# A change to a kernel

A Trainium2 kernel in raw Bass. Each change is traced through the code before it is run; then its result is given, and at the end why.

## The inputs

From the reference program:

~~~python
kernel_name = 'mk_gnn_resnorm_d2_gnn_r8_a703b8'
~~~

The reference program's inputs, by name, type and shape:

~~~text
x: float32 [6250, 160]
src: int32 [200000]
dst: int32 [200000]
edge_attr_16: float32 [200000, 16]
edge_attr_32: float32 [200000, 32]
edge_attr_4: float32 [200000, 4]
node_vec1: float32 [6250, 1]
L0_gnn_W1: float32 [64, 8, 64]
L0_gnn_W2: float32 [32, 8, 64]
L0_gnn_W3: float32 [64, 8, 32]
L0_gnn_W4: float32 [32, 8, 32]
L0_gnn_Wm: float32 [160, 160]
L0_gnn_bm: float32 [160]
L0_gnn_Wu: float32 [320, 160]
L0_gnn_bu: float32 [160]
L1_gnn_Wfc1: float32 [16, 64]
L1_gnn_Wfc2: float32 [64, 192]
L1_gnn_Wsc0: float32 [64, 64]
L1_gnn_Wsc1: float32 [32, 32]
L1_gnn_Wl1_0: float32 [64, 64]
L1_gnn_Wl1_1: float32 [32, 32]
L1_gnn_Wl2_s: float32 [96, 64]
L1_gnn_Wl2_v: float32 [96, 32]
L1_gnn_Wa: float32 [96, 1]
~~~

## The kernel

This version passes the check below. Parts that the changes do not touch are left out, as marked.

~~~python
import concourse.bass as bass
from concourse import mybir
from contextlib import ExitStack
import numpy as np
fp32 = mybir.dt.float32
bf16 = mybir.dt.bfloat16
i32 = mybir.dt.int32
ALU = mybir.AluOpType
ACT = mybir.ActivationFunctionType
AX = mybir.AxisListType
P = 128
N_NODES = 6250
# ... lines 13 to 15 left out
TILES = 1568
# ... lines 17 to 25 left out
VW = 8
EP = 16
EPOCHS = TILES // EP
MASK_PARTS = 4
MASK_TILES = EP // MASK_PARTS
BLOCKS = -(-TILES // P)
SRC_BUCKETS = -(-N_NODES // P)
GROUP_ROWS = 512
GROUP_UNROLL = 16
GROUP_ROUNDS = -(-((N_EDGES + SRC_BUCKETS * (GROUP_ROWS - 1)) // GROUP_ROWS) // GROUP_UNROLL)
GROUPS_MAX = GROUP_ROUNDS * GROUP_UNROLL
TRASH = GROUPS_MAX * GROUP_ROWS
MSG = 162
# ... lines 39 to 47 stand in the diff
LAST_QUAD = N_EDGES // QUAD_EDGES
NODE_BUCKETS = -(-N_NODES // 32)
# ... lines 50 to 52 left out
class Grouping:
    def __init__(self, name, shift, by_tile):
        self.name, self.shift, self.by_tile = name, shift, by_tile
        self.width = 1 << shift
        self.buckets = -(-N_NODES // self.width)
        self.step = SPAN // self.width
        self.tiles = -(-N_EDGES // P)
        self.tile_cols = -(-(self.tiles + ROUND) // P)
        most = self.tiles + self.buckets // self.step if by_tile else self.buckets + N_EDGES // P
        self.visits = -(-most // ROUND) * ROUND
        self.cols = -(-self.visits // P)
class Rank:
# ... lines 65 to 70 left out
def alloc_rank(ctx, nc, g, banks, counts_only, stage="", beside=None, room=None):
    R = Rank()
    def sb(n, s, d=fp32):
        return ctx.enter_context(nc.sbuf_tensor(f"{stage}{g.name}_{n}", s, d))
    def sem(n):
        return nc.alloc_semaphore(name=f"{stage}{g.name}_{n}")
    R.digits = beside.digits if beside else sb("digits", [P, 2, TILES], bf16)
    R.onehot_hi = sb("onehot_hi", [P, 2, GROUPS, HI], bf16)
    R.onehot_lo = sb("onehot_lo", [P, 2, GROUPS, LO], bf16)
    R.by_group = sb("by_group", [P, Q, LO])
    R.small = sb("small", [P, 16, LO]) if room is None else room(16 * LO).rearrange("p (a l) -> p a l", l=LO)
    R.small_i = sb("small_i", [P, 2, LO], i32)
    row = P * g.tile_cols if g.by_tile else g.buckets
    R.vb_row = sb("vb_row", [P, row + 1])
    R.s_row = sb("s_row", [P, g.buckets])
    R.ds_row = sb("ds_row", [P, row])
    R.mask = sb("mask", [P, row])
    R.junk = sb("junk", [P, row])
    R.ones = sb("ones", [P, row])
    R.vtab = sb("vtab", [P, 4, g.cols])
    R.vtab_i = sb("vtab_i", [P, g.cols], i32)
    if not counts_only:
        R.digit_i = beside.digit_i if beside else sb("digit_i", [P, TILES], i32)
        R.hi_t = sb("hi_t", [P, Q, P], bf16)
        R.hi_t32 = sb("hi_t32", [P, Q, P])
        R.earlier = sb("earlier", [P, GROUPS, P], bf16)
        R.count = sb("count", [P, Q, 4, LO]) if room is None else room(Q * 4 * LO).rearrange("p (q g l) -> p q g l", q=Q, g=4)
        R.fresh = sb("fresh", [P, Q, 4, LO]) if room is None else room(Q * 4 * LO).rearrange("p (q g l) -> p q g l", q=Q, g=4)
        R.picked = sb("picked", [P, GROUPS, LO]) if room is None else room(GROUPS * LO).rearrange("p (g l) -> p g l", l=LO)
        R.pos_f = sb("pos_f", [P, TILES]) if room is None else room(TILES)
        R.ps_t, R.ps_eq, R.ps_g, R.ps_h, R.ps_s = banks
    if g.by_tile:
        R.tile_last = sb("tile_last", [P, g.tile_cols])
        R.last_row = sb("last_row", [P, row + 1])
        R.steps_i = sb("steps_i", [P, row], i32)
    R.s_onehot_ready = sem("onehot_ready")
    R.s_onehot_counted = sem("onehot_counted")
    R.s_counted = sem("counted")
    R.s_sums_ready = sem("sums_ready")
    R.s_sums_done = sem("sums_done")
    R.s_hi_t_ps = sem("hi_t_ps")
    R.s_hi_t_ready = sem("hi_t_ready")
    R.s_eq_ps = sem("eq_ps")
    R.s_earlier_ready = sem("earlier_ready")
    R.s_hist_ps = sem("hist_ps")
    R.s_count_ready = sem("count_ready")
    R.s_rank_ps = sem("rank_ps")
    R.s_rank_read = sem("rank_read")
    R.s_dve = sem("dve")
    R.s_digits = sem("digits")
    R.s_tables_ready = sem("tables_ready")
    R.s_tables_out = sem("tables_out")
    R.s_rows_in = sem("rows_in")
    R.s_visits_ready = sem("visits_ready")
    R.s_visits_out = sem("visits_out")
# ... lines 126 to 137 left out
        last = nc.vector.tensor_tensor(
            tile[:, par, :, :], R.digits[:, d, bass.ds(step * GROUPS, GROUPS)].unsqueeze(2).broadcast_to([P, GROUPS, size]),
            C["iota"][:, 0:size].unsqueeze(1).broadcast_to([P, GROUPS, size]), ALU.is_equal)
# ... lines 141 to 143 left out
def rank_counts(nc, R, par, start, stop):
    for q in range(Q):
        hi, lo = (tile[:, par, 4 * q:4 * q + 4, :].rearrange("p g k -> p (g k)") for tile in (R.onehot_hi, R.onehot_lo))
        last = nc.tensor.matmul(R.ps_h[:, q, :, :], hi, lo, start=start and q == 0, stop=stop and q == Q - 1)
    return last
def rank_vector(nc, dve, g, R, C, node, s_node, rounds, counting=True, placing=True):
    done = [0]
    def link(ins):
        done[0] += 1
        ins.then_inc(R.s_dve, 1)
        dve.wait_ge(R.s_dve, done[0])
# ... lines 155 to 166 left out
    small = R.small
# ... lines 168 to 198 left out
    def places():
        first = done[0]
        per_step = 2
        for par in range(2):
            onehots(par, par).then_inc(R.s_onehot_ready, 1)
        def place(step, par):
            base = step * per_step + first
            dve.wait_ge(R.s_hist_ps, step + 1)
            nc.vector.tensor_tensor(R.fresh[:, :, :, :], R.ps_h[:, :, :, :], own, ALU.mult).then_inc(R.s_dve, 1)
            dve.wait_ge(R.s_rank_ps, step + 1)
            nc.vector.tensor_tensor(R.picked[:, :, :], R.ps_g[:, :, :], R.onehot_lo[:, par, :, :], ALU.mult).then_inc(R.s_dve, 1)
            dve.wait_ge(R.s_dve, base + 1)
            nc.vector.tensor_tensor(R.count[:, :, :, :], R.count[:, :, :, :], R.fresh[:, :, :, :], ALU.add).then_inc(R.s_count_ready, 1)
            dve.wait_ge(R.s_dve, base + 2)
            nc.vector.tensor_reduce(R.pos_f[:, bass.ds(step * GROUPS, GROUPS)], R.picked[:, :, :], AX.X, ALU.add).then_inc(R.s_rank_read, 1)
        with dve.Fori(0, STEPS // 2 - 1) as t:
            for par in range(2):
                place(t * 2 + par, par)
                onehots(t * 2 + par + 2, par).then_inc(R.s_onehot_ready, 1)
        for par in range(2):
            place(STEPS - 2 + par, par)
        done[0] = first + per_step * STEPS
# ... lines 221 to 223 left out
        link(nc.vector.tensor_tensor_reduce(out=R.junk[:, 0:n], in0=R.mask[:, 0:n], in1=values, scale=1.0, scalar=0.0,
                                            op0=ALU.mult, op1=ALU.add, accum_out=out))
    def visits_by_tile():
        tiles = P * g.tile_cols
        vb, ds = R.vb_row[:, 0:tiles], R.ds_row[:, :]
# ... lines 229 to 273 left out
        link(nc.vector.tensor_tensor_reduce(out=R.junk[:, :], in0=R.mask[:, :], in1=ones, scale=1.0, scalar=0.0,
                                            op0=ALU.mult, op1=ALU.add, accum_out=R.vtab[:, 0, c:c + 1]))
        link(nc.vector.tensor_tensor_reduce(out=R.junk[:, :], in0=R.mask[:, :], in1=R.ds_row[:, :], scale=1.0, scalar=0.0,
                                            op0=ALU.mult, op1=ALU.add, accum_out=R.vtab[:, 1, c:c + 1]))
# ... lines 278 to 281 left out
def rank_tensor(nc, pe, g, R, C, counting=True, placing=True):
# ... lines 283 to 330 left out
    def places():
        for par in range(2):
            step(par, par, par == 0)
        with pe.Fori(1, STEPS // 2) as t:
            for par in range(2):
                step(t * 2 + par, par, False)
    if placing:
        places()
def rank_scalar(nc, act, g, R, C, D, placing=True):
# ... lines 340 to 348 left out
    def places():
        for s in range(2):
            step(s, s == 0)
        with act.Fori(1, STEPS // 2) as t:
            for par in range(2):
                step(t * 2 + par, False)
# ... lines 355 to 380 left out
def rank_constants(groupings):
    k = np.arange(P)
    gp, hi = k // 32, k % 32
    out = {
        "iota": np.tile(np.arange(P, dtype=np.float32), (P, 1)),
# ... lines 386 to 407 left out
class Scatter:
    def __init__(self, ctx, nc, s_begun, name, width, at):
        self.name, self.width = name, width
        self.stage = at.rearrange("p (r k w) -> p r k w", r=2, k=CHUNK)
        self.place = ctx.enter_context(nc.sbuf_tensor(f"{name}_place", [P, 2, CHUNK], i32))
        self.s_in = [nc.alloc_semaphore(name=f"{name}_in{r}") for r in range(2)]
        self.s_out = [nc.alloc_semaphore(name=f"{name}_out{r}") for r in range(2)]
        self.s_begun = s_begun
        self.s_staged = nc.alloc_semaphore(name=f"{name}_staged")
def load_attributes(engine, S, parts, t, r, size=CHUNK):
    for dram, at in parts:
# ... lines 419 to 433 left out
        at = bass.ds(c * CHUNK, CHUNK)
# ... lines 435 to 450 left out
def load_rank_constants(nc, ctx, sem, A, ident, ident16, iota, first, stage=""):
    G0, G1 = A["groupings"]
    def sb(n, s, d=fp32):
        return ctx.enter_context(nc.sbuf_tensor(stage + n, s, d))
# ... lines 455 to 479 left out
def gnn_kernel(nc, A, out, scratch):
# ... lines 481 to 493 left out
    with outer:
# ... lines 495 to 498 left out
        def sem_in(ctx, stage=""):
            return lambda n: ctx.enter_context(nc.semaphore(stage + n))
        sb = sb_in(outer)
# ... lines 502 to 504 left out
        s_begun = sem_in(outer)("begun")
        ident = sb("ident", [P, P])
        ident16 = sb("ident16", [P, P], bf16)
        iota = sb("iota", [P, P])
# ... lines 509 to 524 left out
        with nc.cleanup_on_exit(), ExitStack() as ctx:
# ... lines 526 to 528 left out
            C, load_constants, make_constants = load_rank_constants(nc, ctx, sem, A, ident, ident16, iota, True)
            rel_row = sb("rel_row", [P, 2, EP * P], mybir.dt.uint8)
# ... lines 531 to 537 stand in the diff
            xw = sb("xw", [P, 2, D0])
            w_xy = sb("w_xy", [P, 768])
            w_z = sb("w_z", [2 * NV, 768])
            xz = sb("xz", [2 * NV, P])
            nat = sb("nat", [P, EP, 4 * 32])
# ... lines 543 to 546 left out
            stage = sb("stage", [P, 2, EP, MSG])
# ... lines 548 to 561 left out
            def load_attributes(sp, n):
                for q in range(4):
                    sp.dma_start(nat[32 * q:32 * q + 32, :, :], attributes[:, bass.ds(n * EP, EP), :]).then_inc(s_nat, 16)
            def load_rows(sp, n, r):
                flat = rel_rows[bass.ds(n * EP, EP), :].rearrange("(o t) e -> o (t e)", o=1)
                sp.dma_start(rel_row[:, r, :], flat.broadcast_to([P, EP * P])).then_inc(s_rows[r], 16)
            def fill(engine, k, s_done=s_filled):
                row = engine.value_load(fill_i[0:1, k:k + 1], min_val=0, max_val=(GROUPS_MAX - 1) * GROUP_ROWS)
                engine.dma_start(msgs[bass.ds(row, GROUP_ROWS), :].rearrange("(p h j) w -> p h (j w)", p=P, h=2),
                                 zeros[:, :].unsqueeze(1).broadcast_to([P, 2, 2 * MSG])).then_inc(s_done, 16)
# ... lines 572 to 591 left out
            def keep(r, bank, at, size, c, b, factor):
                nc.scalar.activation(by_node[:, r, c, b], bank[:, at:at + size].rearrange("p (b c) -> p c b", b=8), ACT.Copy, scale=factor).then_inc(s_ev, 1)
# ... lines 594 to 605 left out
            def pick(n, r):
                at = neg_at[:, bass.ds(n * EP, EP)].unsqueeze(2).broadcast_to([P, EP, VW])
                offset = iota[:, 0:VW].unsqueeze(1).broadcast_to([P, EP, VW])
                nc.vector.scalar_tensor_tensor(sel[:, r, :].rearrange("p (k v) -> p k v", v=VW), at, node_no[:, 0:1], offset,
                                               ALU.add, ALU.is_equal).then_inc(s_sel, 1)
            with ExitStack() as pro:
# ... lines 612 to 618 left out
                local_t = sb("local_t", [P, BLOCKS, P], bf16)
                in_t = sb("in_t", [P, 3, BLOCKS, P], bf16)
# ... lines 621 to 628 stand in the diff
                before = sb("before", [P, P])
                first_i = sb("first_i", [1, TILES], i32)
                first_f = sb("first_f", [1, EPOCHS, EP])
                neg_f = first_f
                base_f = sb("base_f", [1, EPOCHS])
                small = sb("small", [P, 8, SRC_BUCKETS])
                small_i = sb("small_i", [P, 2, SRC_BUCKETS], i32)
                fill_i = sb("fill_i", [1, SRC_BUCKETS], i32)
# ... lines 637 to 639 left out
                end_col = sb("end_col", [SRC_BUCKETS, 1])
                group_f = spent[0:1, GROUPS_MAX:3 * GROUPS_MAX].rearrange("o (a n) -> o a n", a=2)
                ps_x = ps("ps_x", [P, 4, 512])
# ... lines 643 to 652 left out
                s_bucket_ps, s_local_ps, s_bucket, s_local = (sem(n) for n in ("bucket_ps", "local_ps", "bucket", "local"))
                s_rel, s_rel_u8 = sem("rel"), sem("rel_u8")
                s_base, s_neg, s_neg_ps, s_neg_at = (sem(n) for n in ("base", "neg", "neg_ps", "neg_at"))
                s_small, s_sums_ps, s_ends = (sem(n) for n in ("small", "sums_ps", "ends"))
                s_off, s_eq, s_run, s_took = (sem(n) for n in ("off", "eq", "run", "took"))
                s_end_ps, s_end, s_past, s_group_ps, s_group = (sem(n) for n in ("end_ps", "end", "past", "group_ps", "group"))
                with nc.Block() as block:
                    @block.sync
                    def _(sp):
# ... lines 662 to 668 left out
                        sp.dma_start(before[:, :], A["before"]).then_inc(s_made, 16)
# ... lines 670 to 713 left out
                    def _(dve):
                        nc.vector.memset(w_z[NV:2 * NV, :], 0.0).then_inc(s_zero, 1)
                        nc.vector.memset(xz[NV:2 * NV, :], 0.0).then_inc(s_zero, 1)
                        nc.vector.memset(ones16[:, :], 1.0).then_inc(s_made, 16)
                        nc.vector.memset(one[:, :], 1.0).then_inc(s_made, 16)
                        nc.vector.memset(all_ones[:, :], 1.0).then_inc(s_made, 16)
                        nc.vector.memset(pos_f[:, 0:TILES - PAD_TILES], 0.0).then_inc(s_made, 16)
# ... lines 721 to 735 left out
                        nc.vector.scalar_tensor_tensor(rel[:, :, :], dst_t[:, :, :], float(N_NODES - 1), first[:, :].unsqueeze(2).broadcast_to([P, BLOCKS, P]),
                                                       ALU.min, ALU.subtract).then_inc(s_rel, 1)
                        done = [0]
                        def link(ins):
                            done[0] += 1
                            ins.then_inc(s_small, 1)
                            dve.wait_ge(s_small, done[0])
                        dve.wait_ge(s_counted, SRC_BUCKETS)
                        link(nc.vector.tensor_copy(small[:, 0, :], ps_n[:, 0:SRC_BUCKETS]))
                        dve.wait_ge(s_sums_ps, 1)
                        link(nc.vector.tensor_copy(small[:, 1:3, :], ps_n[:, 64:64 + 2 * SRC_BUCKETS].rearrange("p (a k) -> p a k", a=2)))
# ... lines 747 to 749 left out
                        link(nc.vector.tensor_scalar(small[:, 4, :], small_i[:, 1, :], 1.0, None, ALU.max))
# ... lines 751 to 757 stand in the diff
                        dve.wait_ge(s_bucket, 1)
# ... lines 759 to 777 stand in the diff
                            if u:
                                take(u - 1)
                            if u == UNITS:
# ... lines 781 to 785 left out
                        nc.vector.tensor_copy(end_col[:, :], ps_n[0:SRC_BUCKETS, 200:201]).then_inc(s_end, 1)
                        dve.wait_ge(s_end, 1)
                        nc.vector.tensor_scalar(past[0:SRC_BUCKETS, :], group_no[0:SRC_BUCKETS, :], end_col[:, 0:1], None, ALU.is_ge).then_inc(s_past, 1)
                        nc.vector.tensor_scalar(group_f[0:1, 1, :], group_no[0:1, :], small[0:1, 5, SRC_BUCKETS - 1:SRC_BUCKETS], None, ALU.is_ge).then_inc(s_group, 1)
                        nc.vector.tensor_scalar(small[0:1, 7, 1:2], small[0:1, 5, SRC_BUCKETS - 1:SRC_BUCKETS], -1.0, None, ALU.add).then_inc(s_group, 1)
# ... lines 791 to 798 left out
                        nc.vector.tensor_scalar(small[0:1, 7, 2:3], small[0:1, 5, SRC_BUCKETS - 1:SRC_BUCKETS], float(GROUP_UNROLL - 1), None, ALU.add).then_inc(s_group, 1)
# ... lines 800 to 804 left out
                    def _(act):
                        act.wait_ge(s_bucket_ps, 1)
                        nc.scalar.copy(bucket[:, :], ps_x[:, :, :].rearrange("p a b -> p (a b)")[:, 0:TILES]).then_inc(s_bucket, 1)
# ... lines 808 to 810 left out
                        def find(c):
                            if c:
# ... lines 813 to 819 stand in the diff
                            find(c)
                        act.wait_ge(s_local_ps, 1)
                        nc.scalar.copy(loc[:, :], ps_x[:, :, :].rearrange("p a b -> p (a b)")[:, 0:TILES]).then_inc(s_local, 1)
# ... lines 823 to 827 left out
                        def node_offsets(c):
                            act.wait_ge(s_neg_ps, c + 1)
                            nc.scalar.copy(neg_at[:, c * SPANC:(c + 1) * SPANC], ps_w[:, 0:SPANC]).then_inc(s_neg_at, 1)
# ... lines 831 to 860 left out
                    def _(pe):
# ... lines 862 to 865 left out
                        for b in range(BLOCKS):
                            cols, rows = rows_of(bucket_t, b)
# ... lines 868 to 879 left out
                        for b in range(BLOCKS):
                            cols, rows = rows_of(local_t, b)
# ... lines 882 to 885 left out
                        nc.tensor.matmul(ps_n[:, 64 + SRC_BUCKETS:64 + 2 * SRC_BUCKETS], before[:, :], small[:, 0, :], start=True, stop=True).then_inc(s_sums_ps, 1)
# ... lines 887 to 894 left out
                        nc.tensor.matmul(ps_n[0:SRC_BUCKETS, 200:201], small[0:1, 5, :], one[0:1, :], start=True, stop=True).then_inc(s_end_ps, 1)
# ... lines 896 to 907 left out
                        for c in range(1, SPANS):
                            node_offsets(c)
                        pe.wait_ge(s_past, 1)
                        nc.tensor.matmul(ps_n[0:1, 0:GROUPS_MAX], one[0:SRC_BUCKETS, :], past[0:SRC_BUCKETS, :], start=True, stop=True).then_inc(s_group_ps, 1)
            with ExitStack() as main:
                sb, ps = sb_in(main), ps_in(main)
# ... lines 914 to 921 stand in the diff
                ps_m = [ps(f"ps_m{b}", [P, 512]) for b in range(4)]
# ... lines 923 to 930 stand in the diff
                BANKS = len(ps_m)
                ps_xt = ps_m[0][:, 2 * D0:2 * D0 + P]
                ps_xz = ps_m[1][0:NV, 2 * D0:2 * D0 + P]
                PAIRS0 = EP // 2
# ... lines 935 to 952 left out
                with nc.Block(no_gpsimd_drain=True) as block:
                    @block.sync
                    def _(sp):
# ... lines 956 to 968 left out
                        for flat, tile, s_free, s_in in ((A["src"], nat, s_flip, s_src_q), (A["dst"], flipped, s_mask, s_dst_q)):
                            flat = flat.rearrange("p t -> (p t)")
                            to = quads(tile)
                            sp.wait_ge(s_free, EPOCHS)
                            sp.dma_start(to[:, 0:QB, :], flat[0:QB * P * QUAD_EDGES].rearrange("(b p e) -> p b e", p=P, e=QUAD_EDGES)).then_inc(s_in, 16)
                            sp.dma_start(to[0:QR, QB, :], flat[QB * P * QUAD_EDGES:].rearrange("(p e) -> p e", e=QUAD_EDGES)).then_inc(s_in, 16)
                        sp.wait_ge(s_filled, 16 * (SRC_BUCKETS - len(FILLS_POOL)))
                    @block.gpsimd
                    def _(pool):
                        def scatter(t, r, first=False, last=False):
                            n = t * 2 + r
                            if not first:
                                pool.wait_ge(s_out[r], t * (16 * EP))
                                pool.sem_inc(s_begun, 1)
                            pool.wait_ge(s_place, n + 1)
                            pool.wait_ge(s_loc, n + 1)
                            for g in range(PAIRS0):
# ... lines 986 to 992 left out
                                pool.sem_inc(s_begun, 1)
# ... lines 994 to 996 left out
                        pool.wait_ge(s_filled, 16 * (SRC_BUCKETS - len(FILLS_POOL)))
# ... lines 998 to 1000 left out
                        with pool.Fori(1, EPOCHS // 2 - 1) as t:
                            for r in range(2):
                                scatter(t, r)
                        for r in range(2):
                            scatter(EPOCHS // 2 - 1, r, last=r == 1)
                        for r in range(2):
                            pool.wait_ge(s_out[r], 16 * EP * (EPOCHS // 2))
                    @block.vector
                    def _(dve):
# ... lines 1010 to 1058 stand in the diff
                            if not first:
                                dve.wait_ge(s_mask, n)
# ... lines 1061 to 1066 left out
                            for part in range(MASK_PARTS):
                                cols = slice(part * MASK_TILES * P, (part + 1) * MASK_TILES * P)
                                for half in range(2):
                                    last = nc.vector.scalar_tensor_tensor(turned[:, r, half, cols], rel_row[:, r, cols], quarter[:, half:half + 1], flat[:, cols],
                                                                          ALU.is_equal, ALU.mult)
                            last.then_inc(s_mask, 1)
                        def products(t, r):
                            n = t * 2 + r
                            for c, ready in ((S_, 6), (X_, YEV), (slice(NV + NS, D0), YEV)):
# ... lines 1076 to 1081 left out
                        def quad_tables():
                            links = [0]
                            def link(ins):
                                links[0] += 1
                                ins.then_inc(s_quad, 1)
                                dve.wait_ge(s_quad, links[0])
# ... lines 1088 to 1090 left out
                            dve.wait_ge(s_attr, EPOCHS * 3)
# ... lines 1092 to 1140 left out
                            nc.vector.tensor_scalar(split_q[:, 1, :], ps_at[:, 0:QUADS], row_no[:, 0:1], None, ALU.is_gt)
                        for r in range(2):
# ... lines 1143 to 1163 stand in the diff
                    def _(act):
                        def turn_xt():
# ... lines 1166 to 1170 left out
                            act.wait_ge(s_attr, n * 3 - 3)
                            keep_first(r, ps_y)
# ... lines 1173 to 1191 stand in the diff
                                turn_xt()
                            if g == 1 and ahead:
                                turn_xz()
                            nc.scalar.copy(stage[:, r, 2 * g:2 * g + 2, 0:D0], ps_m[g % BANKS][:, 0:2 * D0].rearrange("p (k c) -> p k c", k=2)).then_inc(s_mev, 1)
                        def epoch(t, r, counted, first=False, last=False, span=None):
                            n = t * 2 + r
                            if not first:
                                act.wait_ge(s_out[r], t * (16 * EP))
                            nc.scalar.copy(stage[:, r, :, D0 + 1], loc[:, bass.ds(n * EP, EP)]).then_inc(s_loc, 1)
                            if counted is not None:
                                act.wait_ge(s_kept, counted)
                            nc.scalar.copy(place[:, r, :], pos_f[:, bass.ds(n * EP, EP)]).then_inc(s_place, 1)
# ... lines 1204 to 1210 stand in the diff
                                message(n, r, g, not last)
# ... lines 1212 to 1235 stand in the diff
                                act.wait_ge(s_quad_ps, c * (QB + 1) + b + 1)
                                nc.scalar.copy(table[:, b * P:b * P + rows, :].rearrange("p j v -> p v j"),
                                               ps_m[b][:, :].rearrange("p (v j) -> p v j", v=QUAD)[:, :, 0:rows]).then_inc(s_tabs, 1)
                    @block.tensor
                    def _(pe):
# ... lines 1241 to 1267 left out
                        def epoch(t, r, ahead=True):
                            n = t * 2 + r
                            for g in range(4):
                                messages(t, r, g, ahead)
                            if ahead:
                                step_a(n + 2)
                            for g in range(4, PAIRS0):
                                messages(t, r, g, ahead)
                            if ahead:
                                step_bc(n + 2)
# ... lines 1278 to 1474 left out
                def link(ins):
                    done[0] += 1
                    ins.then_inc(s_dve, 1)
                    dve.wait_ge(s_dve, done[0])
# ... lines 1479 to 1846 left out
        with ExitStack() as ctx:
# ... lines 1848 to 1864 left out
            def cols(i):
                return slice(i * P, i * P + P)
            with nc.Block() as block:
# ... lines 1868 to 1911 left out
                def _(act):
# ... lines 1913 to 1922 left out
                    def scaled(i):
# ... lines 1924 to 1926 left out
                        nc.scalar.activation(out_fs[:, i % FB, :, :], ps_fs[i % TB][:, 0:2 * D0].rearrange("p (c d) -> p c d", c=2), ACT.Copy,
                                             scale=vec[:, i:i + 1]).then_inc(s_fs, 1)
# ... lines 1929 to 1970 left out
        def edge_records(ctx, sem):
# ... lines 1972 to 2004 left out
            s_run = sem("run")
# ... lines 2006 to 2057 left out
            def vector(dve):
# ... lines 2059 to 2099 left out
                def running(k, par, at, first=False):
                    if at == 0 and not first:
                        dve.wait_ge(s_st[par], (k - par) * (STORED // 2))
                    if at % 2 == 0:
                        dve.wait_ge(s_m, k * PAIRS + at // 2 + 1)
                    no = k * BATCH1 + at
                    before = run[:, par, at - 1, :] if at else run[:, 1 - par, BATCH1 - 1, :]
                    if not (first and k == 0 and at == 0):
                        dve.wait_ge(s_run, no)
                    v = at % 2
                    nc.vector.scalar_tensor_tensor(run[:, par, at, :], before, same[:, bass.ds(no, 1)],
                                                   ps_m[:, at // 2 % 2, v * W1_:(v + 1) * W1_], ALU.mult, ALU.add).then_inc(s_run, 1)
# ... lines 2112 to 2192 left out
            def tensor(pe):
# ... lines 2194 to 2241 left out
                def batch(t, h, first=0, last=0):
                    k, before = t * AHEAD + h, (h - 1) % AHEAD
# ... lines 2244 to 2299 left out
            s_last = sem("last")
# ... lines 2301 to 2950 left out
def kernel(**inputs):
# ... lines 2952 to 2957 left out
    cols = _vectors_by_component(32)
# ... lines 2959 to 3010 left out
    S = {"rec0": scratch("rec0", (SLOTS, 34)), "rec1": scratch("rec1", (SLOTS, 22)), "f": scratch("f", (NODE_ROWS, 160)),
         "base": scratch("base", (NODE_ROWS, 160)), "sums": scratch("sums", (G1.visits, P, 161)), "tables0": tables(G0), "tables1": tables(G1)}
# ... lines 3013 to 3019 left out
~~~

## The check

Each version is built for the chip and then run in the instruction-level simulator with its race detector on. The run must end, and the outputs must be finite and agree with the reference within bounds. A version can fail by a data race, a semaphore race, a deadlock, NaN or inf, wrong values, a read of memory that it has not written, or a refusal by the build. The simulator fills memory that was never written with NaN and refuses most reads of bytes that still belong to an earlier tile.

## Change 1, to the kernel above

~~~diff
--- before.py
+++ after.py
@@ -39,9 +39,27 @@
 PAD_TILES = TILES - N_EDGES // P
 SPANS = 7
 SPANC = TILES // SPANS
-SPAN_PAIRS = SPANC // (2 * EP)
-UNITS = SRC_BUCKETS // SPAN_PAIRS
-FIRST_UNITS = (UNITS + 1) // 2
+UNITS = 7
+class SpanRank:
+    def __init__(self, pairs, start, next_pairs, before):
+        self.pairs, self.start = pairs, start
+        self.units = -(-SRC_BUCKETS // pairs)
+        self.first_units = (self.units + 1) // 2
+        self.cols = next_pairs * 2 * EP
+        self.offset = before - start * self.units
+    def halves(self, r):
+        return range(0, self.first_units) if r == 0 else range(self.first_units, self.units)
+    def before(self, t):
+        return t * self.units + self.offset
+FIRST_PAIRS, SECOND_PAIRS, SPAN_PAIRS = 3, 4, 7
+FIRSTC = FIRST_PAIRS * 2 * EP
+RANK0 = SpanRank(FIRST_PAIRS, 0, SECOND_PAIRS, 0)
+RANK1 = SpanRank(SECOND_PAIRS, FIRST_PAIRS, SPAN_PAIRS, FIRST_PAIRS * RANK0.units)
+RANK2 = SpanRank(SPAN_PAIRS, FIRST_PAIRS + SECOND_PAIRS, SPAN_PAIRS, FIRST_PAIRS * RANK0.units + SECOND_PAIRS * RANK1.units)
+LAST_START = EPOCHS // 2 - SPAN_PAIRS
+RANK_COLS = max(R.pairs * R.units for R in (RANK0, RANK1, RANK2))
+EQ_HALF = max(R.first_units * R.cols for R in (RANK0, RANK1, RANK2))
+EQ_COLS = EQ_HALF + max((R.units - R.first_units) * R.cols for R in (RANK0, RANK1, RANK2))
 QUAD = 4
 QUADS = TILES // QUAD
 QUAD_EDGES = QUAD * P
@@ -531,7 +549,7 @@
             pos_f = sb("pos_f", [P, TILES])
             loc = sb("loc", [P, TILES], bf16)
             bucket = sb("bucket", [P, TILES], bf16)
-            next_place = sb("next_place", [P, SRC_BUCKETS])
+            next_place = sb("next_place", [P, RANK_COLS])
             base_i = sb("base_i", [1, EPOCHS], i32)
             neg_at = sb("neg_at", [P, TILES + 2 * EP], bf16)
             zeros = sb("zeros", [P, 2 * MSG])
@@ -621,8 +639,8 @@
                 rel = sb("rel", [P, BLOCKS, P], mybir.dt.uint8)
                 first = sb("first", [P, BLOCKS])
                 rel_u8 = sb("rel_u8", [P, BLOCKS, P], mybir.dt.uint8)
-                off = sb("off", [P, UNITS, SPANC], bf16)
-                eq = sb("eq", [P, SRC_BUCKETS, SPANC], bf16)
+                off = sb("off", [P, UNITS, FIRSTC], bf16)
+                eq = sb("eq", [P, SRC_BUCKETS, FIRSTC], bf16)
                 ones16 = sb("ones16", [P, SPANC], bf16)
                 one = sb("one", [P, 1])
                 all_ones = sb("all_ones", [P, P])
@@ -751,7 +769,8 @@
                         link(nc.vector.tensor_tensor_scan(small[:, 5, :], ones16[:, 0:SRC_BUCKETS], small[:, 4, :], 0.0, ALU.mult, ALU.add))
                         link(nc.vector.tensor_tensor(small[:, 6, :], small[:, 5, :], small[:, 4, :], ALU.subtract))
                         link(nc.vector.scalar_tensor_tensor(small[:, 6, :], small[:, 6, :], float(GROUP_ROWS), small[:, 2, :], ALU.mult, ALU.add))
-                        link(nc.vector.tensor_scalar(next_place[:, :], small[:, 6, :], -1.0, None, ALU.add))
+                        link(nc.vector.memset(next_place[:, SRC_BUCKETS:], 0.0))
+                        link(nc.vector.tensor_scalar(next_place[:, 0:SRC_BUCKETS], small[:, 6, :], -1.0, None, ALU.add))
                         link(nc.vector.tensor_scalar(small[0:1, 7, :], small[0:1, 5, :], float(GROUP_ROWS), -float(GROUP_ROWS), ALU.mult, ALU.add))
                         nc.vector.tensor_copy(fill_i[:, :], small[0:1, 7, :]).then_inc(s_ends, 1)
                         dve.wait_ge(s_made, 16 * 9)
@@ -759,19 +778,19 @@
                         dve.wait_ge(s_local, 1)
                         bits = eq[:, :, :].bitcast(mybir.dt.uint16)
                         def running(u):
-                            return ps_x[:, u % 4 // 2, u % 2 * 256:u % 2 * 256 + SPANC]
+                            return ps_x[:, u % 4 // 2, u % 2 * 256:u % 2 * 256 + FIRSTC]
                         def count(u):
                             if u >= 4:
                                 dve.wait_ge(s_took, 2 * (u - 4) + 2)
                             if u % UNITS == 0:
                                 dve.wait_ge(s_eq, u // UNITS + 1)
-                            nc.vector.tensor_tensor_scan(running(u), ones16[:, :], eq[:, u, :], next_place[:, u:u + 1], ALU.mult, ALU.add).then_inc(s_run, 1)
+                            nc.vector.tensor_tensor_scan(running(u), ones16[:, 0:FIRSTC], eq[:, u, :], next_place[:, u:u + 1], ALU.mult, ALU.add).then_inc(s_run, 1)
                         def take(u):
                             dve.wait_ge(s_run, u + 1)
                             if u:
                                 dve.wait_ge(s_took, 2 * u - 1)
-                            nc.vector.copy_predicated(pos_f[:, 0:SPANC], bits[:, u, :], running(u)).then_inc(s_took, 1)
-                            nc.vector.tensor_copy(next_place[:, u:u + 1], running(u)[:, SPANC - 1:SPANC]).then_inc(s_took, 1)
+                            nc.vector.copy_predicated(pos_f[:, 0:FIRSTC], bits[:, u, :], running(u)).then_inc(s_took, 1)
+                            nc.vector.tensor_copy(next_place[:, u:u + 1], running(u)[:, FIRSTC - 1:FIRSTC]).then_inc(s_took, 1)
                         for u in range(SRC_BUCKETS + 1):
                             if u < SRC_BUCKETS:
                                 count(u)
@@ -813,7 +832,7 @@
                                 act.wait_ge(s_eq, c)
                             for u in range(UNITS):
                                 k = c * UNITS + u
-                                nc.scalar.activation(off[:, u, :], bucket[:, 0:SPANC], ACT.Abs, bias=iota[:, k:k + 1], scale=-1.0).then_inc(s_off, 1)
+                                nc.scalar.activation(off[:, u, :], bucket[:, 0:FIRSTC], ACT.Abs, bias=iota[:, k:k + 1], scale=-1.0).then_inc(s_off, 1)
                             act.wait_ge(s_off, (c + 1) * UNITS)
                             nc.scalar.activation(eq[:, c * UNITS:(c + 1) * UNITS, :], off[:, :, :], ACT.Relu, bias=1.0, scale=-1.0).then_inc(s_eq, 1)
                         for c in range(2):
@@ -914,8 +933,7 @@
                 by_attr = sb("by_attr", [P, 2, EP, D0, 2])
                 flipped = sb("flipped", [P, EP * 4, 32])
                 turned = sb("turned", [P, 2, 2, EP * P])
-                eq = sb("eq2", [P, UNITS, SPANC], bf16)
-                off = sb("off2", [P, FIRST_UNITS, SPANC], bf16)
+                eq = sb("eq2", [P, EQ_COLS], bf16)
                 found = sb("found", [P, SPANC])
                 place = sb("place", [P, 2, EP], i32)
                 ps_y = [ps(f"ps_y{b}", [P, 512]) for b in range(3)]
@@ -923,8 +941,9 @@
                 ps_at = ps("ps_at", [P, 512])
                 s_ones, s_eq, s_run, s_took, s_next = (sem(n) for n in ("ones2", "eq2", "run2", "took2", "next2"))
                 s_fresh, s_kept, s_off = sem("fresh2"), sem("kept2"), sem("off2")
-                def unit_parts(r):
-                    return range(0, FIRST_UNITS) if r == 0 else range(FIRST_UNITS, UNITS)
+                def eq_of(R, r):
+                    n = len(R.halves(r)) * R.cols
+                    return eq[:, r * EQ_HALF:r * EQ_HALF + n].rearrange("p (u c) -> p u c", c=R.cols)
                 s_mask, s_flip, s_attr = sem("mask"), sem("flip"), sem("attr")
                 s_msg, s_mev, s_loc, s_place = sem("msg"), sem("mev"), sem("loc"), sem("place")
                 s_out = [sem(f"out{r}") for r in range(2)]
@@ -1010,49 +1029,50 @@
                         dve.wait_ge(s_set, 64)
                         ps_one = ps_at[:, 0:1]
                         ps_run = ps_at[:, 512 - 2 * SPANC:512].rearrange("p (a c) -> p a c", a=2)
-                        bits = eq[:, :, :].bitcast(mybir.dt.uint16)
                         nc.vector.memset(ps_one, 1.0).then_inc(s_ones, 1)
                         nc.vector.memset(found[:, :], 0.0).then_inc(s_ones, 1)
                         dve.wait_ge(s_ones, 2)
-                        def places(t, at, key, fresh, s, lo, hi):
+                        def places(R, t, at, key, fresh, s, r):
+                            lo, hi = R.halves(r).start, R.halves(r).stop
+                            eq_r, before = eq_of(R, r), R.before(t)
+                            bits = eq_r.bitcast(mybir.dt.uint16)
+                            first = isinstance(t, int) and t == 0
                             def count(i):
-                                if i == 0 and at is not None:
-                                    dve.wait_ge(s_took, t * UNITS)
-                                    dve.wait_ge(s_next, t * UNITS)
+                                if i == 0 and not first:
+                                    dve.wait_ge(s_took, before)
+                                    dve.wait_ge(s_next, before)
                                     dve.wait_ge(s_kept, t)
-                                elif i > 1 or (i and at is not None):
-                                    dve.wait_ge(s_took, t * UNITS + (i - 1))
-                                    dve.wait_ge(s_next, t * UNITS + (i - 1))
-                                if i in (0, FIRST_UNITS):
+                                elif i > 1 or (i and not first):
+                                    dve.wait_ge(s_took, before + (i - 1))
+                                    dve.wait_ge(s_next, before + (i - 1))
+                                if i in (0, R.first_units):
                                     dve.wait_ge(s_eq, t * 2 + (1 if i == 0 else 2))
-                                nc.vector.tensor_tensor_scan(ps_run[:, i % 2, :], ps_one.broadcast_to([P, SPANC]), eq[:, i, :],
+                                nc.vector.tensor_tensor_scan(ps_run[:, i % 2, 0:R.cols], ps_one.broadcast_to([P, R.cols]), eq_r[:, i - lo, :],
                                                              next_place[:, bass.ds(key + i, 1)], ALU.mult, ALU.add).then_inc(s_run, 1)
                             def take(i):
                                 if i:
-                                    dve.wait_ge(s_took, t * UNITS + i)
-                                dve.wait_ge(s_run, t * UNITS + (i + 1))
+                                    dve.wait_ge(s_took, before + i)
+                                dve.wait_ge(s_run, before + (i + 1))
                                 dve.sem_inc(s_begun, 1)
-                                nc.vector.copy_predicated(found[:, :], bits[:, i, :], ps_run[:, i % 2, :]).then_inc(s_took, 1)
-                                nc.vector.tensor_copy(next_place[:, bass.ds(key + i, 1)], ps_run[:, i % 2, SPANC - 1:SPANC]).then_inc(s_next, 1)
-                            cols = slice(SPANC, 2 * SPANC) if at is None else bass.ds(at, SPANC)
+                                nc.vector.copy_predicated(found[:, 0:R.cols], bits[:, i - lo, :], ps_run[:, i % 2, 0:R.cols]).then_inc(s_took, 1)
+                                nc.vector.tensor_copy(next_place[:, bass.ds(key + i, 1)], ps_run[:, i % 2, R.cols - 1:R.cols]).then_inc(s_next, 1)
                             if fresh and lo == 0:
-                                if at is not None:
+                                if not first:
                                     dve.wait_ge(s_kept, t)
                                 nc.vector.tensor_copy(found[:, SPANC - PAD_TILES:], pad_place[:, :]).then_inc(s_fresh, 1)
-                                if s is None:
-                                    dve.wait_ge(s_fresh, 1)
-                                else:
-                                    dve.wait_ge(s_fresh, s + 1)
+                                dve.wait_ge(s_fresh, s + 1)
+                                if not first:
                                     dve.sem_inc(s_begun, 1)
                             for i in range(lo, hi + 1):
                                 if i < hi:
                                     count(i)
                                 if i > lo:
                                     take(i - 1)
-                            if hi == UNITS:
-                                dve.wait_ge(s_took, t * UNITS + UNITS)
+                            if r:
+                                dve.wait_ge(s_took, before + R.units)
                                 dve.sem_inc(s_begun, 1)
-                                nc.vector.tensor_copy(pos_f[:, cols], found[:, :]).then_inc(s_kept, 1)
+                                cols = slice(at, at + R.cols) if isinstance(at, int) else bass.ds(at, R.cols)
+                                nc.vector.tensor_copy(pos_f[:, cols], found[:, 0:R.cols]).then_inc(s_kept, 1)
                         def masks(t, r, first=False):
                             n = t * 2 + r
                             dve.wait_ge(s_nat, n * 64 + 64)
@@ -1143,21 +1163,26 @@
                             masks(0, r, r == 0)
                             products(0, r)
                             select(1, r)
-                        places(0, None, 0, True, None, 0, UNITS)
-                        def pair(t, *span):
+                        for r in range(2):
+                            places(RANK0, 0, FIRSTC, 0, True, 0, r)
+                        def pair(t, *rank):
                             for r in range(2):
                                 masks(t, r)
                                 products(t, r)
                                 select(t + 1, r)
-                                if span:
-                                    places(t, *span, *((FIRST_UNITS, UNITS) if r else (0, FIRST_UNITS)))
-                        with dve.Fori(1, SPAN_PAIRS) as c:
-                            pair(c, SPANC, c * UNITS, False, None)
-                        with dve.Fori(1, SPANS - 1) as s:
-                            pair(s * SPAN_PAIRS, (s + 1) * SPANC, 0, True, s)
+                                if rank:
+                                    R, *where = rank
+                                    places(R, t, *where, r)
+                        with dve.Fori(1, RANK0.pairs) as c:
+                            pair(c, RANK0, FIRSTC, c * RANK0.units, False, None)
+                        pair(RANK1.start, RANK1, RANK2.start * 2 * EP, 0, True, 1)
+                        with dve.Fori(1, RANK1.pairs) as c:
+                            pair(c + RANK1.start, RANK1, RANK2.start * 2 * EP, c * RANK1.units, False, None)
+                        with dve.Fori(2, SPANS) as s:
+                            pair(s * SPAN_PAIRS - SPAN_PAIRS, RANK2, s * SPANC, 0, True, s)
                             with dve.Fori(1, SPAN_PAIRS) as c:
-                                pair(s * SPAN_PAIRS + c, (s + 1) * SPANC, c * UNITS, False, None)
-                        with dve.Fori((SPANS - 1) * SPAN_PAIRS, EPOCHS // 2) as t:
+                                pair(s * SPAN_PAIRS - SPAN_PAIRS + c, RANK2, s * SPANC, c * RANK2.units, False, None)
+                        with dve.Fori(LAST_START, EPOCHS // 2) as t:
                             pair(t)
                         quad_tables()
                     @block.scalar
@@ -1173,19 +1198,22 @@
                         def keep_bc(n, r):
                             act.wait_ge(s_y, n * 2 + 2)
                             keep_rest(r, ps_y)
-                        def find(t, r, at, key):
-                            units = unit_parts(r)
-                            cols = slice(SPANC, 2 * SPANC) if at is None else bass.ds(at, SPANC)
-                            if at is not None or r:
+                        def find(R, t, r, at, key, left=None):
+                            units, eq_r, before = R.halves(r), eq_of(R, r), R.before(t)
+                            cols = slice(at, at + R.cols) if isinstance(at, int) else bass.ds(at, R.cols)
+                            first = isinstance(t, int) and t == 0
+                            if not first:
+                                L = left or R
+                                act.wait_ge(s_took, before + (0 if r else L.first_units - L.units))
+                                act.sem_inc(s_begun, 1)
+                            if not first or r:
                                 act.wait_ge(s_eq, t * 2 + r)
                                 act.sem_inc(s_begun, 1)
                             for i in units:
-                                nc.scalar.activation(off[:, i - units.start, :], bucket[:, cols], ACT.Abs, bias=iota[:, bass.ds(key + i, 1)], scale=-1.0).then_inc(s_off, 1)
-                            act.wait_ge(s_off, t * UNITS + units.stop)
-                            if at is not None:
-                                act.wait_ge(s_took, t * UNITS + (units.stop - UNITS))
+                                nc.scalar.activation(eq_r[:, i - units.start, :], bucket[:, cols], ACT.Abs, bias=iota[:, bass.ds(key + i, 1)], scale=-1.0).then_inc(s_off, 1)
+                            act.wait_ge(s_off, before + units.stop)
                             act.sem_inc(s_begun, 1)
-                            nc.scalar.activation(eq[:, units.start:units.stop, :], off[:, 0:len(units), :], ACT.Relu, bias=1.0, scale=-1.0).then_inc(s_eq, 1)
+                            nc.scalar.activation(eq_r, eq_r, ACT.Relu, bias=1.0, scale=-1.0).then_inc(s_eq, 1)
                         def message(n, r, g, ahead):
                             act.wait_ge(s_msg, n * PAIRS0 + (PAIRS0 + g + 1))
                             if g == 0 and ahead:
@@ -1204,7 +1232,8 @@
                             for g in range(4):
                                 message(n, r, g, not last)
                             if span:
-                                find(t + 1, r, *span)
+                                R, *where = span
+                                find(R, t + 1, r, *where)
                             if not last:
                                 keep_a(n + 2, r)
                             for g in range(4, PAIRS0):
@@ -1212,24 +1241,30 @@
                             if not last:
                                 keep_bc(n + 2, r)
                         for r in range(2):
-                            find(0, r, None, 0)
+                            find(RANK0, 0, r, FIRSTC, 0)
                         for r in range(2):
-                            epoch(0, r, None, first=True, span=(SPANC, UNITS))
+                            epoch(0, r, None, first=True, span=(RANK0, FIRSTC, RANK0.units))
                         def pair(t, span=None):
                             for r in range(2):
                                 epoch(t, r, t, span=span)
-                        with act.Fori(2, SPAN_PAIRS) as c:
-                            pair(c - 1, (SPANC, c * UNITS))
-                        with act.Fori(1, SPANS - 1) as s:
-                            pair(s * SPAN_PAIRS - 1, ((s + 1) * SPANC, 0))
+                        with act.Fori(2, RANK0.pairs) as c:
+                            pair(c - 1, (RANK0, FIRSTC, c * RANK0.units))
+                        pair(RANK1.start - 1, (RANK1, RANK2.start * 2 * EP, 0, RANK0))
+                        with act.Fori(1, RANK1.pairs) as c:
+                            pair(c + (RANK1.start - 1), (RANK1, RANK2.start * 2 * EP, c * RANK1.units))
+                        pair(RANK2.start - 1, (RANK2, 2 * SPANC, 0, RANK1))
+                        with act.Fori(1, SPAN_PAIRS) as c:
+                            pair(c + (RANK2.start - 1), (RANK2, 2 * SPANC, c * RANK2.units))
+                        with act.Fori(3, SPANS) as s:
+                            pair(s * SPAN_PAIRS - (SPAN_PAIRS + 1), (RANK2, s * SPANC, 0))
                             with act.Fori(1, SPAN_PAIRS) as c:
-                                pair(s * SPAN_PAIRS + c - 1, ((s + 1) * SPANC, c * UNITS))
-                        pair((SPANS - 1) * SPAN_PAIRS - 1)
-                        with act.Fori((SPANS - 1) * SPAN_PAIRS, EPOCHS // 2 - 1) as t:
+                                pair(s * SPAN_PAIRS - (SPAN_PAIRS + 1) + c, (RANK2, s * SPANC, c * RANK2.units))
+                        pair(LAST_START - 1)
+                        with act.Fori(LAST_START, EPOCHS // 2 - 1) as t:
                             for r in range(2):
-                                epoch(t, r, (SPANS - 1) * SPAN_PAIRS)
+                                epoch(t, r, LAST_START)
                         for r in range(2):
-                            epoch(EPOCHS // 2 - 1, r, (SPANS - 1) * SPAN_PAIRS, last=True)
+                            epoch(EPOCHS // 2 - 1, r, LAST_START, last=True)
                         for c, table in enumerate((src_q, dst_q)):
                             for b in range(QB + 1):
                                 rows = P if b < QB else QR
~~~

### Trace

1. The diff, hunk by hunk.
 - Constants: `UNITS = 7` is now fixed. `SpanRank` gives RANK0, RANK1 and RANK2, with `LAST_START`, `RANK_COLS`, `EQ_HALF`, `EQ_COLS`.
 - `next_place` is widened to `RANK_COLS`.
 - Prologue `off` and `eq` shrink to FIRSTC columns.
 - A `memset` of the `next_place` tail is added on `s_small`, and the prologue scan, take and Abs are cut to FIRSTC.
 - Main `eq2` becomes flat `[P, EQ_COLS]`, `off2` is gone, and `eq_of` carves the halves.
 - Vector `places` takes a rank, and the loops around it are re-split.
 - Scalar `find` does Abs and Relu in one buffer with an earlier `s_took` wait, and its loops are re-split.

2. Numbers. SRC_BUCKETS = 49 and EPOCHS//2 = 49.
 - RANK0: pairs 3, start 0, units 17, first_units 9, cols 128, offset 0.
 - RANK1: pairs 4, start 3, units 13, first_units 7, cols 224, offset 51-39 = 12.
 - RANK2: pairs 7, start 7, units 7, first_units 4, cols 224, offset 103-49 = 54.
 - RANK_COLS = max(51, 52, 49) = 52.
 - EQ_HALF = max(1152, 1568, 896) = 1568. The second half needs max(1024, 1344, 672) = 1344, so EQ_COLS = 2912. LAST_START = 42.

3. Do the column ranges tile pos_f? The prologue fills 0:96, used by pairs 0 to 2. RANK0 at FIRSTC = 96 fills 96:224, for pairs 3 to 6. RANK1 at 7*32 = 224 fills 224:448, for pairs 7 to 13. RANK2 at s*224, s = 2..6, fills 448:1568. There is no gap, and each bucket's counter advances in column order.

4. Are the added buckets harmful? RANK0 visits keys 0..50 and RANK1 visits 0..51. `next_place[:, SRC_BUCKETS:]` is set to 0.0 before any read, and iota has 128 columns. Real edges have buckets 0..48, so the extra masks are zero on columns 96:448. The padded tiles are in the last span, where RANK2 visits exactly 0..48. Nothing is placed wrongly, and the scan over those keys stays at 0.

5. The added `link` shifts later `s_small` counts by one. The small rows 0 to 6 that PE reads (`small[:, 0, :]`, `small[0:1, 5, :]`) are finished before it, so thresholds for those rows keep their meaning. Later consumers of row 7 and fill_i are shown using `s_ends` and `s_group`. Some of the waits are left out; nothing printed outside `link`, whose own `done[0]` moves with the counts, depends on the shifted counts.

6. Prologue. Scalar `find(c)` still writes seven units per round into `eq[:, c*UNITS:...]`, now 96 wide, and 7*7 = 49. `running(u)` is 96 columns at offset 0 or 256 of a bank. Write, scan and take all use FIRSTC, and the carry is column 95. `spent` is defined in omitted lines. If it views eq, the new 9408 bytes still hold 3*GROUPS_MAX fp32 for a GROUPS_MAX of at most 512 (6144 bytes), the PSUM row limit of the last matmul.

7. Vector trips.
 - Prelude: `places(RANK0, 0, ...)`, r = 0 does i = 0..8, r = 1 does 9..16, and kept becomes 1.
 - `Fori(1, 3)`: c = 1, 2 with keys 17 and 34; before = 17, 34; kept reaches 3.
 - `pair(3, RANK1, 224, 0, True, 1)`: before = 51, s_kept >= 3, s_fresh >= 2.
 - c = 1..3: t = 4..6, before 64, 77, 90, keys up to 39+12 = 51, inside 52.
 - s = 2: t = 7, before = 103, s_fresh >= 3. Last: s = 6, c = 6, t = 41, before = 341, total took 348, kept 42.
 Each threshold equals the number of earlier increments.

8. Odd half boundary: in RANK0, does i = 9 overwrite a live ps_run slot? It uses slot 1, last read by take(7). `count(9)` waits took >= 8 and next >= 8, which are take(7)'s two readers. take(8) in slot 0 is followed by count(10), which waits took and next >= 9. At the next pair, `count(0)` waits the full `before` on both. The slots are protected despite both 9 and 17 being odd.

9. The found buffer. The fresh copy writes its tail after s_kept >= t and is waited on by `s_fresh, s + 1`. RANK0 reads only 0:128 of found, and every real column gets a matching bucket, so stale RANK0 values in RANK1's span are replaced. For i = 0, count(0) already waited for all earlier takes and the kept copy. For the first call, the memset is waited through `s_ones, 2`.

10. Scalar trips: `find(RANK0, 0, r)`; epoch 0 finds t = 1 with key 17; `Fori(2, 3)` runs once, pair 1 finding 2 with key 34; pair 2 finds 3 (RANK1, left RANK0); c = 1..3 gives pairs 3..5 finding 4..6; pair 6 finds 7; pairs 7..12 find 8..13 at 448. s = 3: pair 13 finds 14 at 672, and the inner loop gives pairs 14..19. s = 6: pair 34 finds 35, and pairs 35..40 find 36..41. Then pair 41, the loop 42..47, and 48 last. Keys and columns agree with the Vector side for every t.

11. In-place eq: can Abs overwrite a mask still being read? `act.wait_ge(s_took, before + (0 if r else L.first_units - L.units))` precedes it. At t = 3, r = 0: 51+9-17 = 43, which is 34+9, the end of pair 2's first half. At t = 7, r = 0 with left = RANK1: 103+7-13 = 97 = 90+7. For r = 1 all of the previous pair is done. The halves begin at 0 and 1568 in every rank, so differing widths never overlap the other half. Each take waits on its scan through s_run, so took covers both mask readers. The previous Relu is covered by `s_eq, t*2 + r`.

12. Relu after Abs: s_off rises by one per unit and the wait is `before + units.stop`, so 9, 17, 26 and so on, which matches. ScalarE reads and writes the same elements of one AP, with values up to 51 exact in bf16. Both operands are SBUF, and the uint16 bitcast keeps the element size. All are legal forms.

13. Could the earlier took wait deadlock? Act epoch(t, 0) waits for places(t, 0). Vector reaches that after masks and products of pair t, which need act work of pair t-1 only, and s_eq 2t+1, posted by find(t, 0) in epoch(t-1, 0). In epoch(0, 1) took >= 17 comes from Vector's prelude, fed by the two opening finds, which wait on no took. The old thresholds had the same position in the epoch, so no cycle forms.

14. pos_f readers: pair(t) waits s_kept >= t before the place copy. Pair 3 reads from column 96 after kept 3, when RANK0 is complete. Pair 7 reads 224 after kept 7. Pairs 1 and 2 read 32:96, which main never writes. From 42 on the wait is 42, equal to the total.

15. Space: eq2 plus off2 went from 2464 to 2912 bf16 columns, +896 bytes, and next_place +12 bytes. The total cannot be formed from the printed lines; the growth is small.

16. Weighing: no fault is found. The riskiest new access is the Abs write into the mask buffer at a rank change, closed by the s_took wait together with the halves that begin at 0 and 1568 in every rank. Residual doubt lies in the unseen SBUF total, `spent`, and any hidden s_small count. The forecast is a pass.

Verdict before the run: it passes the check (chance of passing: 85 in 100).

### Result

The version passed the check.

## Why change 1 passed

A near version failed with a data race:

~~~text
RaceCondition: Single-core race (core 0)
READ(eq2) without proper synchronization with prior op WRITE(eq2) which is Activation instruction #254, but this READ is only synchronized with Activation instructions through #240.
Prior Instruction I-4681 : ACT Activation out=[dt.bfloat16@eq2_set+1120:[[2912, 128], [1, 224]]] in=[dt.bfloat16@bucket_set+224:[[1568, 128], [1, 224]], dt.float32@iota_set+5:[[128, 128], [1, 1]], -1, 0] func=ActivationFunctionType.Abs  update:S[off2]++1
[cut]
~~~

From that version to this one (the hunks that bear on the fault; 5 others are left out):

~~~diff
--- before.py
+++ after.py
@@ -59,5 +59,6 @@
 LAST_START = EPOCHS // 2 - SPAN_PAIRS
 RANK_COLS = max(R.pairs * R.units for R in (RANK0, RANK1, RANK2))
-EQ_COLS = max(R.units * R.cols for R in (RANK0, RANK1, RANK2))
+EQ_HALF = max(R.first_units * R.cols for R in (RANK0, RANK1, RANK2))
+EQ_COLS = EQ_HALF + max((R.units - R.first_units) * R.cols for R in (RANK0, RANK1, RANK2))
 QUAD = 4
 QUADS = TILES // QUAD
@@ -1209,8 +1211,8 @@
                                 act.sem_inc(s_begun, 1)
                             for i in units:
-                                nc.scalar.activation(eq_r[:, i, :], bucket[:, cols], ACT.Abs, bias=iota[:, bass.ds(key + i, 1)], scale=-1.0).then_inc(s_off, 1)
+                                nc.scalar.activation(eq_r[:, i - units.start, :], bucket[:, cols], ACT.Abs, bias=iota[:, bass.ds(key + i, 1)], scale=-1.0).then_inc(s_off, 1)
                             act.wait_ge(s_off, before + units.stop)
                             act.sem_inc(s_begun, 1)
-                            nc.scalar.activation(eq_r[:, units.start:units.stop, :], eq_r[:, units.start:units.stop, :], ACT.Relu, bias=1.0, scale=-1.0).then_inc(s_eq, 1)
+                            nc.scalar.activation(eq_r, eq_r, ACT.Relu, bias=1.0, scale=-1.0).then_inc(s_eq, 1)
                         def message(n, r, g, ahead):
                             act.wait_ge(s_msg, n * PAIRS0 + (PAIRS0 + g + 1))
~~~

The riskiest point is the change from RANK0 to RANK1. For t = 3, r = 0, `find` waits only for `s_took` >= 51 + 9 - 17 = 43, the end of pair 2's first half. RANK0's second half (units 9 to 16) may still be read while ScalarE writes RANK1's first seven masks in place.

The line that keeps this safe is `eq[:, r * EQ_HALF:r * EQ_HALF + n]`. RANK1's first half is columns 0:1568, and RANK0's second half is 1568:2592, so they never meet.

The near version packed the halves by each rank's own width: its `EQ_COLS` was the largest `R.units * R.cols`, and its Abs wrote `eq_r[:, i, :]` with `i` counted across both halves (its view line is not printed). RANK0's second half was then 1152:2176 and RANK1's first half 0:1568, sharing 1152:1568. The message names an Abs write at column 1120, width 224, with `bucket_set+224` and `iota_set+5`: RANK1's unit 5, key 5, columns 1120:1344. Those columns meet RANK0's units 9 and 10 (1152:1408). The reader is cut from the message; likely it is pair 2's second-half scan or `copy_predicated`.

The rule, from the code and the message: a half-by-half `s_took` threshold protects a buffer only if the new rank's first half misses the bytes of the old rank's second half. `EQ_COLS` is 2912 in both versions, so the split costs no space.

On a chip. No chip run of this version is shown, and a pass in the simulator leaves that open.

The trace in hindsight. The forecast was right. Step 11 decided it: it worked out the threshold 43 at t = 3 and closed the overlap with halves that begin at 0 and 1568. Step 13 says the old thresholds "had the same position in the epoch"; that holds for `find` as a whole, though inside it the `s_took` wait moved ahead of the Abs instructions. Step 6 on `spent` and `GROUPS_MAX`, step 5 on later `s_small` waits, parts of step 13 and the total in step 15 rested on left-out lines. The pass settles, for the simulator and build, the doubts over SBUF space, `spent` and a hidden `s_small` count.

To carry over. When a double-buffered region is re-carved with a different width between phases, and waits release one half at a time, compute both phases' byte ranges at the transition and check that the new first half misses the old second half.
